# A change to a kernel

A Trainium2 kernel in raw Bass. Each change is traced through the code before it is run; then its result is given, and at the end why.

## The inputs

From the reference program:

~~~python
kernel_name = 'mk_conv_seq_d1_conv_nchw16_fcec8b'
_drawn_inputs = setup_inputs
def setup_inputs(seed: int = 0):
    np.random.seed(seed)
    _w = jnp.asarray
    def _rec_inputs():
        import jax
        import jax.numpy as jnp
        _gk = jax.random.key(seed)
        x = -0.003879 + 1.002 * jax.random.normal(jax.random.fold_in(_gk, 1), (1, 16, 88, 88), jnp.float32)
        return x
    x = _rec_inputs()
    def _L0_conv_setup():
        import jax, jax.numpy as jnp
        import numpy as np
        NMEM, NSEQ, C, WF, HF = (30, 16, 256, 22, 22)
        WL, HL = (88, 88)
        ALPHA = 20.0
        def _bilinear(x, size):
            return jax.image.resize(x, x.shape[:-2] + tuple(size), method='bilinear', antialias=False)
        key = jax.random.key(seed)
        k1, k2, k3, k4 = jax.random.split(key, 4)
        return {'test_scores': jax.random.normal(k1, (1, NSEQ, WL, HL), jnp.float32), 'train_labels': jax.random.uniform(k2, (NMEM, NSEQ, WL, HL), jnp.float32), 'test_feat': jax.random.normal(k3, (1, NSEQ, C, WF, HF), jnp.float32), 'train_feats': jax.random.normal(k4, (NMEM, NSEQ, C, WF, HF), jnp.float32), 'softmax_temp': jnp.full((1,), 50.0, jnp.float32)}
    _L0_conv_all = _L0_conv_setup()
    _L0_conv_in = {k: v for k, v in _L0_conv_all.items() if k in ('train_labels', 'test_feat', 'train_feats', 'softmax_temp', )}
    del _L0_conv_all
    return {
        "x": x,
        "L0_conv_train_labels": _L0_conv_in["train_labels"],
        "L0_conv_test_feat": _L0_conv_in["test_feat"],
        "L0_conv_train_feats": _L0_conv_in["train_feats"],
        "L0_conv_softmax_temp": _L0_conv_in["softmax_temp"],
    }
def setup_inputs(seed=0):
    import zlib
    import numpy as np
    out = dict(_drawn_inputs(seed))
    spreads = {}
    factors = {'L0_conv_train_labels': 6.938, 'L0_conv_test_feat': 6.713, 'L0_conv_train_feats': 6.945}
    for name, (base, spread) in spreads.items():
        noise = np.random.default_rng([zlib.crc32(name.encode()), seed]).standard_normal(out[name].shape)
        drawn = base * np.exp(spread * noise) if base else spread * noise
        out[name] = jnp.asarray(drawn.astype(out[name].dtype))
    for name, factor in factors.items():
        out[name] = (out[name] * factor).astype(out[name].dtype)
    return out
~~~

## The kernel

This version passes the check below.

~~~python
from contextlib import ExitStack
import concourse.bass as bass
from concourse import mybir
ALU = mybir.AluOpType
ACT = mybir.ActivationFunctionType
AX = mybir.AxisListType
F32 = mybir.dt.float32
F32R = mybir.dt.float32r
I32 = mybir.dt.int32
BF16 = mybir.dt.bfloat16
P = 128
NMEM, NSEQ, C, WF, HF = 30, 16, 256, 22, 22
WL, HL = 88, 88
PIX = WF * HF
CC = C // P
KT = 4
KP = PIX // KT
ZC = 32
U = 6
BODIES = NMEM // U
PAIRS = NMEM * NSEQ
SLOT = NMEM + 1
NCOL = NSEQ * SLOT
COLS = 32 + NCOL
DIV = 7
AHEAD = U - 1
ROWS = NMEM // 2
WIN = 5
WP = WIN * WF
WINDOWS = [4 * w for w in range(5)] + [HF - WIN]
UPS = 4
VAR = 16 + 2
ALPHA = 20.0
LIMIT = 64.0
STEPS = 3
RSQ = 3 + 3 * STEPS
MAGIC = 0x5F3759DF
def upsampling():
    import numpy as np
    def line(n_in, n_out):
        w = np.zeros((n_in, n_out), np.float32)
        for o in range(n_out):
            at = (o + 0.5) * n_in / n_out - 0.5
            lo = int(np.floor(at))
            for i, f in ((lo, 1 - (at - lo)), (lo + 1, at - lo)):
                w[min(max(i, 0), n_in - 1), o] += f
        return w
    rows = line(WF, WL)
    up = np.zeros((WIN, WF, VAR, WL), np.float32)
    for k in range(16):
        v, f = k // UPS, (k % UPS + 0.5) / UPS
        up[v, :, k] = (1 - f) * rows
        up[v + 1, :, k] = f * rows
    up[0, :, 16] = rows
    up[WIN - 1, :, 17] = rows
    return up.reshape(WP, VAR * WL)
def selector():
    import numpy as np
    s = np.zeros((KT, ZC // 2, 2, 2, ZC // 2), np.float32)
    for r in range(ZC // 2):
        for d in range(2):
            s[:, r, d, d, r] = 1.0
    return s.reshape(P, ZC)
GROUPS = 22
def groups(eng, work):
    with eng.Fori(0, 5) as w:
        for v in range(4):
            work(w * 4 + v, v % 2, [(0, w * 16 + (2 + 4 * v), 4)])
    work(20, 0, [(0, 82, 4)])
    work(21, 1, [(0, 0, 2), (2, 86, 2)])
def build(nc, x, labels, test_feat, train_feats, temp, c_ident, c_sel, c_up, out):
    with ExitStack() as ctx:
        def sb(name, shape, dt=F32):
            return ctx.enter_context(nc.sbuf_tensor(name, shape, dt))
        def sem(name):
            return ctx.enter_context(nc.semaphore(name))
        raw_all = sb("raw_all", [P, U, CC, PIX])
        raw = [raw_all[:, s] for s in range(U)]
        hi = [sb(f"hi{s}", [P, CC, PIX], F32R) for s in range(U)]
        lo = [sb(f"lo{s}", [P, CC, PIX], F32R) for s in range(U)]
        sq = [sb(f"sq{s}", [P, CC, PIX]) for s in range(2)]
        sumsq = [sb(f"sumsq{s}", [P, 2, KT, P]) for s in range(U // 2)]
        norms = sb("norms", [P, 2 * KT, 32])
        seed = sb("seed", [P, 2 * KT])
        root_a = sb("root_a", [P, 2 * KT])
        root_b = sb("root_b", [P, 2 * KT])
        rk = [sb(f"rk{s}", [P, 2 * KT]) for s in range(U // 2)]
        prob = [sb(f"prob{s}", [KP, KT, PIX]) for s in range(2)]
        z_all = sb("z_all", [KP, ROWS * 258])
        z_rows = z_all[:, :].rearrange("p (r x) -> p r x", r=ROWS)
        z_labels = z_rows[:, :, 0:256:ZC].rearrange("p r (b t) -> p r b t", b=2)
        z = [sb(f"z{s}", [KP, KT * ZC]) for s in range(2)]
        lab_raw = sb("lab_raw", [2 * 32, WF // 2, 2, HL])
        lab_rows = sb("lab_rows", [2 * 32, WF // 2, HF, 2])
        lab_down = sb("lab_down", [2 * 32, PIX // 2])
        lab = sb("lab", [KP, NMEM, KT])
        te_raw = sb("te_raw", [P, CC, PIX])
        te_sq = sb("te_sq", [P, CC, PIX])
        te_ss = sb("te_ss", [P, KT, P])
        te_norms = sb("te_norms", [P, KT, 32])
        te_rk = sb("te_rk", [P, KT])
        te_diag = sb("te_diag", [KP, KT, KP])
        te_hi = sb("te_hi", [P, 2 * CC * PIX], F32R)
        te_lo = sb("te_lo", [P, 2 * CC * PIX], F32R)
        sums = [sb(f"sums{g}", [P, PIX]) for g in range(2)]
        rden = sb("rden", [WP, 6, 2, ROWS])
        dev = sb("dev", [WP, 6, SLOT])
        dsum = sb("dsum", [WP, 6])
        down_hi = sb("down_hi", [WP, 6, COLS], F32R)
        down_lo = sb("down_lo", [WP, 6, COLS], F32R)
        up = sb("up", [WP, VAR, WL], F32R)
        ident = sb("ident", [P, P])
        ones = sb("ones", [P, P])
        sel = sb("sel", [P, ZC])
        tempc = sb("tempc", [P, 1])
        zeros = sb("zeros", [P, 512], BF16)
        bias = sb("bias", [P, 1])
        hot = sb("hot", [1, 1], I32)
        tops = sb("tops", [KP, 2, PIX])
        top = sb("top", [KP, PIX])
        flat = raw_all[:, :, :, :].rearrange("p u c k -> p (u c k)")
        up32 = flat[0:WP, 0:VAR * WL].rearrange("p (v y) -> p v y", v=VAR)
        at = VAR * WL
        xin, mean, var = (
            flat[0:WL, at + NSEQ * HL * b:at + NSEQ * HL * (b + 1)].rearrange("p (n x) -> p n x", x=HL)
            for b in range(3)
        )
        xm = z_all[0:WL, 0:NSEQ * HL]
        up_sq = [prob[b][0:WL, :, 0:PAIRS].rearrange("p j (n m) -> p j n m", m=NMEM) for b in range(2)]
        psum = [ctx.enter_context(nc.psum_tensor(f"banks{h}", [P, 4, 512], F32)) for h in range(2)]
        s_bank = [psum[0][:, t] for t in range(KT)]
        n_bank, pv_bank, m_bank = psum[1][:, 0], (psum[1][:, 1], psum[1][:, 2]), psum[1][:, 3]
        const_in, lab_in, te_in, x_in = sem("const_in"), sem("lab_in"), sem("te_in"), sem("x_in")
        tr_in = [sem(f"tr_in{s}") for s in range(U)]
        inited = sem("inited")
        lab_sum, lab_turned, lab_kept = sem("lab_sum"), sem("lab_turned"), sem("lab_kept")
        squared, rounded, rest, added = sem("squared"), sem("rounded"), sem("rest"), sem("added")
        normed, root = sem("normed"), sem("root")
        scored, exped, z_built, z_ready, weighed = (sem(k) for k in ("scored", "exped", "z_built", "z_ready", "weighed"))
        kept, gathered, divided = sem("kept"), sem("gathered"), sem("divided")
        te_squared, te_added, te_normed, te_diaged, te_spread = (
            sem(k) for k in ("te_squared", "te_added", "te_normed", "te_diaged", "te_spread"))
        te_root, te_scaled, te_rounded, te_ready = (sem(k) for k in ("te_root", "te_scaled", "te_rounded", "te_ready"))
        up_ready, upped, up_squared, up_read, up_reduced = (
            sem(k) for k in ("up_ready", "upped", "up_squared", "up_read", "up_reduced"))
        hot_ready, scaled, maxed, reduced, lowered = (sem(k) for k in ("hot_ready", "scaled", "maxed", "reduced", "lowered"))
        tail, tail_exp, out_done = sem("tail"), sem("tail_exp"), sem("out_done")
        tr_v = train_feats.rearrange("m n (p c) h w -> m n p c (h w)", c=CC)
        te_v = test_feat.rearrange("o n (p c) h w -> (o n) p c (h w)", c=CC)
        lab_v = labels.rearrange("m n (h y r) x -> n h m y r x", h=2, r=UPS)
        def tiles_of(ap):
            return ap.rearrange("p (t k) -> p t k", t=KT)
        def flat_of(ap):
            return ap.rearrange("p n x -> p (n x)")
        def te_part(part, n, c):
            return part[:, bass.ds(n % 2 * (CC * PIX) + c * PIX, PIX)]
        def either(eng, sequences):
            eng.wait_ge(hot_ready, 1)
            is_hot = eng.value_load(hot[0:1, 0:1], min_val=0, max_val=1)
            with eng.If(is_hot == 0):
                sequences(guarded=False)
            with eng.Else():
                sequences(guarded=True)
        block = ctx.enter_context(nc.Block())
        @block.sync
        def _(sp):
            def labels_of(n):
                for h in range(2):
                    sp.dma_start(lab_raw[32 * h:32 * h + NMEM, :, :, :], lab_v[n, h, :, :, 1:3, :]).then_inc(lab_in, 16)
            def next_test(n):
                sp.dma_start(te_raw[:, :, :], te_v[n]).then_inc(te_in, 16)
                labels_of(n)
            sp.dma_start(te_raw[:, :, :], te_v[0]).then_inc(te_in, 16)
            for u in range(2):
                sp.dma_start(raw[u], tr_v[u, 0]).then_inc(tr_in[u], 16)
            sp.dma_start(ident[:, :], c_ident).then_inc(const_in, 16)
            sp.dma_start(sel[:, :], c_sel).then_inc(const_in, 16)
            sp.dma_start(tempc[:, :], temp.rearrange("(o t) -> o t", o=1).broadcast_to((P, 1))).then_inc(const_in, 16)
            sp.wait_ge(inited, 1)
            labels_of(0)
            for u in range(2, U):
                sp.dma_start(raw[u], tr_v[u, 0]).then_inc(tr_in[u], 16)
            def refill(q, m, n, u):
                sp.wait_ge(squared, q - U + 1)
                sp.wait_ge(rounded, q - U + 1)
                sp.wait_ge(rest, q - U + 1)
                sp.dma_start(raw[u], tr_v[m, n]).then_inc(tr_in[u], 16)
            def bodies(n, i0):
                with sp.Fori(i0, BODIES) as i:
                    for u in range(U):
                        refill(n * NMEM + i * U + u, i * U + u, n, u)
            def test_free(n):
                sp.wait_ge(te_scaled, n * CC)
                sp.wait_ge(lab_sum, n * 2)
            test_free(1)
            next_test(1)
            bodies(0, 1)
            with sp.Fori(1, NSEQ - 1) as n:
                test_free(n + 1)
                next_test(n + 1)
                bodies(n, 0)
            test_free(NSEQ)
            next_test(0)
            bodies(NSEQ - 1, 0)
            for u in range(AHEAD):
                refill(PAIRS + u, u, 0, u)
            sp.wait_ge(squared, PAIRS + AHEAD)
            sp.wait_ge(rounded, PAIRS + AHEAD)
            sp.wait_ge(rest, PAIRS + AHEAD)
            sp.dma_start(up32, c_up.rearrange("p (v y) -> p v y", v=VAR)).then_inc(x_in, 16)
            sp.dma_start(xin, x.rearrange("o n y x -> y (o n) x")).then_inc(x_in, 16)
            sp.wait_ge(tail, 4)
            sp.dma_start(out.rearrange("o n y x -> y (o n) x"), var).then_inc(out_done, 16)
            sp.wait_ge(out_done, 16)
        @block.scalar
        def _(act):
            act.sem_inc(exped, KT)
            def prepare(q, s, loads, late=True):
                act.wait_ge(tr_in[s], loads * 16)
                if late or q >= 2:
                    act.wait_ge(added, q - 1)
                act.activation(sq[s % 2][:, :, :], raw[s], ACT.Square).then_inc(squared, 1)
                if late:
                    act.wait_ge(scored, (q - U + 2) * KT)
                act.copy(hi[s][:, :, :], raw[s]).then_inc(rounded, 1)
            def exps(q, duo, u, tiles):
                if 0 in tiles:
                    act.wait_ge(root, (duo + 1) * RSQ)
                    act.wait_ge(weighed, q + 1)
                for t in tiles:
                    act.wait_ge(scored, q * KT + (KT + t + 1))
                    act.activation(prob[u % 2][:, t, :], s_bank[t][0:KP, 0:PIX], ACT.Exp,
                                   scale=rk[u // 2][0:KP, (u % 2) * KT + t:(u % 2) * KT + t + 1]).then_inc(exped, 1)
            def guarded_exps(q, duo, u):
                act.wait_ge(root, (duo + 1) * RSQ)
                act.wait_ge(weighed, q + 1)
                for t in range(KT):
                    act.wait_ge(scored, q * KT + (KT + t + 1))
                    act.activation(prob[u % 2][:, t, :], s_bank[t][0:KP, 0:PIX], ACT.Copy,
                                   scale=rk[u // 2][0:KP, (u % 2) * KT + t:(u % 2) * KT + t + 1]).then_inc(scaled, 1)
                for t in range(KT):
                    act.wait_ge(lowered, q * KT + t + 1)
                    act.activation(prob[u % 2][:, t, :], prob[u % 2][:, t, :], ACT.Exp).then_inc(exped, 1)
            def square_test(n):
                act.wait_ge(te_in, n * 16 + 16)
                act.activation(te_sq[:, :, :], te_raw[:, :, :], ACT.Square).then_inc(te_squared, 1)
            def body(n, i, first, guarded):
                for u in range(U):
                    q = n * NMEM + i * U + u
                    duo = n * (NMEM // 2) + i * (U // 2) + u // 2
                    if not guarded:
                        exps(q, duo, u, (0, 1))
                    prepare(q + AHEAD, (u + AHEAD) % U, n * BODIES + i + ((u + AHEAD) // U + 1))
                    if guarded:
                        guarded_exps(q, duo, u)
                    else:
                        exps(q, duo, u, (2, 3))
                    if first and u == 0:
                        act.wait_ge(te_ready, n + 1)
                        square_test(n + 1)
            square_test(0)
            for q in range(AHEAD):
                prepare(q, q, 1, late=False)
            def sequences(guarded):
                with act.Fori(0, NSEQ) as n:
                    body(n, 0, True, guarded)
                    with act.Fori(1, BODIES) as i:
                        body(n, i, False, guarded)
            either(act, sequences)
            def read_up(g, h, pieces):
                act.wait_ge(upped, g + 1)
                act.wait_ge(up_reduced, g + 1)
                cols = psum[h][0:WL, :, 0:NCOL].rearrange("p j (n m) -> p j n m", m=SLOT)
                act.activation(up_sq[h], cols[:, :, :, 0:NMEM], ACT.Square).then_inc(up_squared, 1)
                for j0, x0, k in pieces:
                    last = act.copy(mean[:, :, bass.ds(x0, k)].rearrange("p n x -> p x n"), cols[:, j0:j0 + k, :, NMEM])
                last.then_inc(up_read, 1)
            act.wait_ge(x_in, 32)
            act.copy(up[:, :, :], up32).then_inc(up_ready, 1)
            act.sem_inc(up_read, 2)
            act.wait_ge(weighed, PAIRS + 2)
            groups(act, read_up)
            act.wait_ge(tail, 2)
            act.activation(xm, xm, ACT.Exp, scale=ALPHA, bias=bias[0:WL, 0:1]).then_inc(tail_exp, 1)
        @block.gpsimd
        def _(pool):
            pool.memset(lab_raw[:, :, :, :], 0.0).then_inc(inited, 1)
            pool.memset(ones[:, :], 1.0).then_inc(inited, 1)
            for s in range(U // 2):
                pool.memset(sumsq[s][:, :, :, :], 1.0).then_inc(inited, 1)
            pool.memset(te_ss[:, :, :], 1.0).then_inc(inited, 1)
            pool.memset(zeros[:, :], 0.0).then_inc(inited, 1)
            for g in range(2):
                pool.memset(sums[g][:, :], 1.0).then_inc(inited, 1)
            pool.memset(z_all[:, :], 0.0).then_inc(inited, 1)
            pool.memset(bias[:, :], -ALPHA).then_inc(inited, 1)
            pool.wait_ge(inited, 11)
            pool.memset(z_rows[:, :, 1:257:ZC], 1.0).then_inc(inited, 1)
            pool.sem_inc(z_ready, 1)
            def sequences(guarded):
                with pool.Fori(0, NSEQ) as n:
                    with pool.Fori(0, BODIES) as i:
                        pool.wait_ge(z_built, n + 1)
                        for u in range(U):
                            q = n * NMEM + i * U + u
                            if guarded:
                                pool.wait_ge(maxed, q * 3 + 3)
                            pool.wait_ge(weighed, q + 1)
                            pool.tensor_copy(z[u % 2][:, :], z_all[:, bass.ds((i * U + u) * (KT * ZC), KT * ZC)]).then_inc(z_ready, 1)
                            if guarded:
                                pool.partition_all_reduce(top[:, :], tops[:, 0, :], KP, bass.bass_isa.ReduceOp.max).then_inc(reduced, 1)
            either(pool, sequences)
        @block.vector
        def _(dve):
            def newton(r, a, b, square, out, s, base):
                bits = r.bitcast(I32)
                dve.tensor_scalar(bits, square.bitcast(I32), 1, None, ALU.arith_shift_right).then_inc(s, 1)
                dve.wait_ge(s, base + 1)
                dve.tensor_scalar(bits, bits, -1.0, float(MAGIC), ALU.mult, ALU.add).then_inc(s, 1)
                for k in range(STEPS):
                    at = base + (2 + 3 * k)
                    dve.wait_ge(s, at)
                    dve.tensor_tensor(a, r, r, ALU.mult).then_inc(s, 1)
                    dve.wait_ge(s, at + 1)
                    dve.scalar_tensor_tensor(out=b, in0=a, scalar=-0.5, in1=square, op0=ALU.mult, op1=ALU.mult).then_inc(s, 1)
                    dve.wait_ge(s, at + 2)
                    dve.scalar_tensor_tensor(out=out if k == STEPS - 1 else r, in0=b, scalar=1.5, in1=r,
                                             op0=ALU.add, op1=ALU.mult).then_inc(s, 1)
            def prepare(q, s, late=True):
                dve.wait_ge(squared, q + 1)
                dve.tensor_tensor(sumsq[s // 2][:, s % 2, :, 0:KP], tiles_of(sq[s % 2][:, 0, :]), tiles_of(sq[s % 2][:, 1, :]),
                                  ALU.add).then_inc(added, 1)
                dve.wait_ge(rounded, q + 1)
                dve.tensor_tensor(lo[s][:, :, :], raw[s], hi[s][:, :, :].bitcast(F32), ALU.subtract).then_inc(rest, 1)
            def roots(duo, s, late=True):
                dve.wait_ge(normed, duo + 1)
                dve.transpose(norms[:, :, :].rearrange("p a b -> p (a b)"), n_bank[:, 0:2 * P]).then_inc(root, 1)
                dve.wait_ge(root, duo * RSQ + 1)
                if late:
                    dve.wait_ge(exped, (duo - U // 2) * (2 * KT) + (2 * KT + KT))
                newton(seed[:, :], root_a[:, :], root_b[:, :], norms[:, :, 0], rk[s][:, :], root, duo * RSQ + 1)
            def add_labels(n):
                dve.wait_ge(lab_in, n * 32 + 32)
                mid = lab_raw[:, :, :, :].rearrange("p y r (x q) -> p y r x q", q=UPS)
                dve.tensor_tensor(lab_rows[:, :, :, :], mid[:, :, 0, :, 1:3], mid[:, :, 1, :, 1:3], ALU.add).then_inc(lab_sum, 1)
                dve.wait_ge(lab_sum, n * 2 + 1)
                dve.tensor_tensor(lab_down[:, :].rearrange("p (y x) -> p y x", x=HF), lab_rows[:, :, :, 0], lab_rows[:, :, :, 1],
                                  ALU.add).then_inc(lab_sum, 1)
            def keep_labels(n):
                dve.wait_ge(lab_turned, n + 1)
                dve.tensor_scalar(lab[:, :, :].rearrange("p m (h a) -> p a h m", h=2),
                                  m_bank[0:KP, 0:2 * 64].rearrange("p (a h m) -> p a h m", a=2, h=2)[:, :, :, 0:NMEM], 0.25, None,
                                  ALU.mult).then_inc(lab_kept, 1)
            def add_test(n):
                dve.wait_ge(te_squared, n + 1)
                dve.tensor_tensor(te_ss[:, :, 0:KP], tiles_of(te_sq[:, 0, :]), tiles_of(te_sq[:, 1, :]), ALU.add).then_inc(te_added, 1)
            def root_test(n):
                dve.wait_ge(te_normed, n + 1)
                dve.transpose(te_norms[:, :, :].rearrange("p a b -> p (a b)"), m_bank[:, 0:P]).then_inc(te_root, 1)
                dve.wait_ge(te_root, n * RSQ + 1)
                newton(seed[:, 0:KT], root_a[:, 0:KT], root_b[:, 0:KT], te_norms[:, :, 0], te_rk[:, :], te_root, n * RSQ + 1)
                dve.wait_ge(te_root, n * RSQ + RSQ)
                for t in range(KT):
                    dve.tensor_scalar(te_diag[:, t, :], ident[0:KP, 0:KP], te_rk[0:KP, t:t + 1], None, ALU.mult).then_inc(te_diaged, 1)
            def scale_test(n):
                dve.wait_ge(te_spread, n + 1)
                for c in range(CC):
                    dve.scalar_tensor_tensor(out=te_sq[:, c, :].rearrange("p (x y) -> p x y", x=HF),
                                             in0=te_raw[:, c, :].rearrange("p (y x) -> p x y", y=WF),
                                             scalar=tempc[:, 0:1],
                                             in1=m_bank[:, 0:PIX].rearrange("p (y x) -> p x y", y=WF),
                                             op0=ALU.mult, op1=ALU.mult).then_inc(te_scaled, 1)
                dve.wait_ge(te_scaled, n * CC + CC)
                at = n % 2 * (CC * PIX)
                whole = te_sq[:, :, :].rearrange("p c k -> p (c k)")
                dve.tensor_copy(te_hi[:, bass.ds(at, CC * PIX)], whole).then_inc(te_rounded, 1)
                dve.wait_ge(te_rounded, n + 1)
                dve.tensor_tensor(te_lo[:, bass.ds(at, CC * PIX)], whole, te_hi[:, :].bitcast(F32)[:, bass.ds(at, CC * PIX)],
                                  ALU.subtract).then_inc(te_ready, 1)
            def divide(n):
                dve.wait_ge(gathered, n + 1)
                quot = m_bank[0:WP, 0:12 * ZC].rearrange("p (w g d r) -> p w g d r", w=6, g=2, d=2)
                each = dev[:, :, 0:NMEM]
                dve.reciprocal(rden[:, :, :, :], quot[:, :, :, 1, 0:ROWS]).then_inc(divided, 1)
                dve.wait_ge(divided, n * DIV + 1)
                dve.tensor_tensor(each.rearrange("p w (g r) -> p w g r", g=2), quot[:, :, :, 0, 0:ROWS], rden[:, :, :, :],
                                  ALU.mult).then_inc(divided, 1)
                dve.wait_ge(divided, n * DIV + 2)
                dve.tensor_reduce(dsum[:, :], each, AX.X, ALU.add).then_inc(divided, 1)
                dve.wait_ge(divided, n * DIV + 3)
                dve.tensor_scalar(dev[:, :, NMEM], dsum[:, :], 1.0 / NMEM, None, ALU.mult).then_inc(divided, 1)
                dve.wait_ge(divided, n * DIV + 4)
                dve.tensor_tensor(each, each, dev[:, :, NMEM:SLOT].broadcast_to((WP, 6, NMEM)), ALU.subtract).then_inc(divided, 1)
                dve.wait_ge(divided, n * DIV + 5)
                slot = bass.ds(n * SLOT + 1, SLOT)
                dve.tensor_copy(down_hi[:, :, slot], dev[:, :, :]).then_inc(divided, 1)
                dve.wait_ge(divided, n * DIV + 6)
                dve.tensor_tensor(down_lo[:, :, slot], dev[:, :, :], down_hi[:, :, :].bitcast(F32)[:, :, slot],
                                  ALU.subtract).then_inc(divided, 1)
            def lower(q, u):
                p = prob[u % 2]
                dve.wait_ge(scaled, q * KT + KT)
                dve.tensor_tensor(tops[:, 0, :], p[:, 0, :], p[:, 1, :], ALU.max).then_inc(maxed, 1)
                dve.tensor_tensor(tops[:, 1, :], p[:, 2, :], p[:, 3, :], ALU.max).then_inc(maxed, 1)
                dve.wait_ge(maxed, q * 3 + 2)
                dve.tensor_tensor(tops[:, 0, :], tops[:, 0, :], tops[:, 1, :], ALU.max).then_inc(maxed, 1)
                dve.wait_ge(reduced, q + 1)
                for t in range(KT):
                    dve.tensor_tensor(p[:, t, :], p[:, t, :], top[:, :], ALU.subtract).then_inc(lowered, 1)
            def body(n, i, first, guarded):
                for u in range(U):
                    if first and u == 0:
                        dve.wait_ge(lab_kept, n + 1)
                        dve.wait_ge(z_ready, n * NMEM + 1)
                        dve.tensor_copy(z_labels, lab[:, :, :].rearrange("p (r b) t -> p r b t", b=2)).then_inc(z_built, 1)
                    if first and u == 1:
                        divide(n)
                        add_labels(n + 1)
                    if first and u == 2:
                        add_test(n + 1)
                    if first and u == 3:
                        dve.wait_ge(z_built, n + 1)
                        keep_labels(n + 1)
                    if first and u == 4:
                        root_test(n + 1)
                    if first and u == 5:
                        scale_test(n + 1)
                    v = u + AHEAD
                    prepare(n * NMEM + i * U + v, v % U)
                    if u % 2:
                        roots(n * (NMEM // 2) + i * (U // 2) + (u + 3) // 2, (u + 3) % U // 2)
                    if guarded:
                        lower(n * NMEM + i * U + u, u)
            dve.sem_inc(kept, 2)
            dve.wait_ge(inited, 12)
            add_test(0)
            prepare(0, 0, late=False)
            dve.wait_ge(const_in, 48)
            dve.tensor_scalar(hot[:, :], tempc[0:1, :], tempc[0:1, 0:1], LIMIT * LIMIT, ALU.mult, ALU.is_gt).then_inc(hot_ready, 1)
            root_test(0)
            prepare(1, 1, late=False)
            roots(0, 0, late=False)
            scale_test(0)
            prepare(2, 2, late=False)
            add_labels(0)
            prepare(3, 3, late=False)
            roots(1, 1, late=False)
            keep_labels(0)
            prepare(4, 4, late=False)
            def sequences(guarded):
                with dve.Fori(0, NSEQ) as n:
                    body(n, 0, True, guarded)
                    with dve.Fori(1, BODIES) as i:
                        body(n, i, False, guarded)
                    dve.wait_ge(weighed, n * NMEM + (NMEM + 2))
                    dve.wait_ge(gathered, n + 1)
                    for g in range(2):
                        dve.tensor_copy(sums[g][:, :], pv_bank[g][:, 0:PIX]).then_inc(kept, 1)
            either(dve, sequences)
            divide(NSEQ)
            def reduce(g, h, pieces):
                dve.wait_ge(up_squared, g + 1)
                for j0, x0, k in pieces:
                    last = dve.tensor_reduce(var[:, :, bass.ds(x0, k)].rearrange("p n x -> p x n"), up_sq[h][:, j0:j0 + k], AX.X,
                                             ALU.add)
                last.then_inc(up_reduced, 1)
            dve.sem_inc(up_reduced, 2)
            groups(dve, reduce)
            dve.wait_ge(up_reduced, GROUPS + 2)
            dve.wait_ge(z_ready, PAIRS + 1)
            dve.tensor_scalar(xm, flat_of(var), 1.0 / (NMEM - 1), 1.0, ALU.mult, ALU.add).then_inc(tail, 1)
            dve.wait_ge(tail, 1)
            dve.reciprocal(xm, xm).then_inc(tail, 1)
            dve.wait_ge(tail_exp, 1)
            dve.wait_ge(up_read, GROUPS + 2)
            dve.tensor_tensor(xm, xm, flat_of(mean), ALU.mult).then_inc(tail, 1)
            dve.wait_ge(tail, 3)
            dve.tensor_tensor(flat_of(var), xm, flat_of(xin), ALU.add).then_inc(tail, 1)
        @block.tensor
        def _(pe):
            pe.sem_inc(weighed, 2)
            pe.sem_inc(scored, KT)
            def norm(duo, s):
                pe.wait_ge(added, duo * 2 + 2)
                if not (isinstance(duo, int) and duo == 0):
                    pe.wait_ge(root, (duo - 1) * RSQ + 1)
                for g in range(4):
                    mm = pe.matmul(n_bank[32 * g:32 * g + 32, 0:2 * P], ones[:, 0:32], sumsq[s][:, :, :, 32 * g:32 * g + 32],
                                   start=True, stop=True)
                mm.then_inc(normed, 1)
            def scores(q, n, s, t):
                if t == 0:
                    pe.wait_ge(rest, q + 1)
                pe.wait_ge(exped, q * KT + (t + 1))
                for k, (part, c, te) in enumerate([(hi, 0, te_hi), (hi, 0, te_lo), (hi, 1, te_hi), (hi, 1, te_lo),
                                                   (lo, 0, te_hi), (lo, 1, te_hi)]):
                    mm = pe.matmul(s_bank[t][0:KP, 0:PIX], part[s][:, c, t * KP:(t + 1) * KP], te_part(te, n, c),
                                   start=(k == 0), stop=(k == 5))
                mm.then_inc(scored, 1)
            def weigh(q, u):
                pe.wait_ge(z_ready, q + 2)
                pe.wait_ge(exped, q * KT + 2 * KT)
                for t in range(KT):
                    mm = pe.matmul(pv_bank[u % 2][32 * t:32 * t + 32, 0:PIX], z[u % 2][:, t * ZC:(t + 1) * ZC], prob[u % 2][:, t, :],
                                   start=False, stop=False, skip_group_check=True)
                mm.then_inc(weighed, 1)
            def clear(n):
                pe.wait_ge(kept, n * 2 + 2)
                for g in range(2):
                    for t in range(KT):
                        pe.matmul(pv_bank[g][32 * t:32 * t + 32, 0:PIX], zeros[0:KP, 0:32], zeros[0:KP, 0:PIX],
                                  start=True, stop=False, skip_group_check=True)
            def gather(n):
                pe.wait_ge(kept, n * 2 + 2)
                pe.wait_ge(te_scaled, n * CC + CC)
                pe.wait_ge(lab_kept, n + 1)
                for w in range(6):
                    for g in range(2):
                        at = (2 * w + g) * ZC
                        mm = pe.matmul(m_bank[0:WP, at:at + ZC], sums[g][:, WINDOWS[w] * WF:WINDOWS[w] * WF + WP], sel[:, :],
                                       start=True, stop=True)
                mm.then_inc(gathered, 1)
            def turn_labels(n):
                pe.wait_ge(lab_sum, n * 2 + 2)
                for a in range(2):
                    mm = pe.matmul(m_bank[0:KP, a * 64:a * 64 + 62], lab_down[0:62, a * KP:(a + 1) * KP], ident[0:62, 0:62],
                                   start=True, stop=True)
                mm.then_inc(lab_turned, 1)
            def norm_test(n):
                pe.wait_ge(te_added, n + 1)
                if not (isinstance(n, int) and n == 0):
                    pe.wait_ge(lab_kept, n + 1)
                for g in range(4):
                    mm = pe.matmul(m_bank[32 * g:32 * g + 32, 0:P], ones[:, 0:32], te_ss[:, :, 32 * g:32 * g + 32],
                                   start=True, stop=True)
                mm.then_inc(te_normed, 1)
            def spread_test(n):
                pe.wait_ge(te_diaged, n * KT + KT)
                pe.matmul(m_bank[:, 0:PIX], ones[0:KP, :], te_diag[:, :, :].rearrange("p t k -> p (t k)"),
                          start=True, stop=True).then_inc(te_spread, 1)
            def body(n, i, first):
                for u in range(U):
                    q = n * NMEM + i * U + u
                    scores(q, n, u, 0)
                    scores(q, n, u, 1)
                    if u or not first:
                        weigh(n * NMEM + i * U + (u - 1), (u - 1) % U)
                    if u % 2:
                        norm(n * (NMEM // 2) + i * (U // 2) + (u + 3) // 2, (u + 3) % U // 2)
                    scores(q, n, u, 2)
                    scores(q, n, u, 3)
                    if first and u == 0:
                        clear(n)
                        gather(n)
                    if first and u == 2:
                        pe.wait_ge(divided, n * DIV + 2)
                        turn_labels(n + 1)
                    if first and u == 3:
                        norm_test(n + 1)
                    if first and u == 4:
                        spread_test(n + 1)
            pe.wait_ge(inited, 12)
            norm_test(0)
            norm(0, 0)
            pe.wait_ge(const_in, 48)
            spread_test(0)
            norm(1, 1)
            pe.wait_ge(te_scaled, CC)
            turn_labels(0)
            with pe.Fori(0, NSEQ) as n:
                pe.wait_ge(te_ready, n + 1)
                body(n, 0, first=True)
                with pe.Fori(1, BODIES) as i:
                    body(n, i, first=False)
                weigh(n * NMEM + (NMEM - 1), U - 1)
            gather(NSEQ)
            def upsample(g, h, jobs):
                pe.wait_ge(up_read, g + 1)
                for j, (w, k) in enumerate(jobs):
                    pe.matmul(psum[h][0:WL, j, 0:NCOL], up[:, k, :], down_hi[:, w, 32:COLS], start=True, stop=False)
                    mm = pe.matmul(psum[h][0:WL, j, 0:NCOL], up[:, k, :], down_lo[:, w, 32:COLS], start=False, stop=True)
                mm.then_inc(upped, 1)
            pe.wait_ge(exped, PAIRS * KT + KT)
            pe.wait_ge(up_ready, 1)
            pe.wait_ge(divided, (NSEQ + 1) * DIV)
            with pe.Fori(0, 5) as w:
                for v in range(4):
                    upsample(w * 4 + v, v % 2, [(w, 4 * v + k) for k in range(4)])
            upsample(20, 0, [(5, 12 + k) for k in range(4)])
            upsample(21, 1, [(0, 16), (0, 16), (5, 17), (5, 17)])
_INS = ["x", "L0_conv_train_labels", "L0_conv_test_feat", "L0_conv_train_feats", "L0_conv_softmax_temp"]
def kernel(**inputs):
    import numpy as np
    import concourse.bacc as bacc
    from concourse.bass_utils import run_bass_kernel_spmd
    nc = bacc.Bacc("TRN2", target_bir_lowering=False, num_devices=1)
    arrays = {name: np.ascontiguousarray(inputs[name]) for name in _INS}
    arrays |= {"c_ident": np.eye(P, dtype=np.float32), "c_sel": selector(), "c_up": upsampling()}
    args = [nc.dram_tensor(name, a.shape, mybir.dt.from_np(a.dtype), kind="ExternalInput").ap() for name, a in arrays.items()]
    out = nc.dram_tensor("out", (1, NSEQ, WL, HL), F32, kind="ExternalOutput").ap()
    build(nc, *args, out)
    r = run_bass_kernel_spmd(nc, [arrays], core_ids=[0])
    return r.results[0]["out"]
~~~

## The check

Each version is built for the chip and then run in the instruction-level simulator with its race detector on. The run must end, and the outputs must be finite and agree with the reference within bounds. A version can fail by a data race, a semaphore race, a deadlock, NaN or inf, wrong values, a read of memory that it has not written, or a refusal by the build. The simulator fills memory that was never written with NaN and refuses most reads of bytes that still belong to an earlier tile. The race detector takes semaphore waits and drains, with what follows from them, as order. Queue order serves between TensorE's matmuls and transposes, except in the row-tile case below; on another engine it does not order a compute instruction's write after an earlier compute instruction's read, whatever the distance. It also counts as data races, when nothing orders them, two engines on one PSUM bank and 32-partition quadrant, reads included; two matmuls from different row tiles of one tiling mode into one bank and quadrant; and two Pool instructions in which different Q7 cores both read or both write the same 16 partitions, the cores being counted from each operand's start partition. A wait on an engine's compute instruction covers its earlier compute instructions. Most reads of SBUF or PSUM bytes last written under another tensor's name are refused, padding included.

## Change 1, to the kernel above

~~~diff
--- before.py
+++ after.py
@@ -22,7 +22,7 @@
 SLOT = NMEM + 1
 NCOL = NSEQ * SLOT
 COLS = 32 + NCOL
-DIV = 7
+DIV = 2 + 6
 AHEAD = U - 1
 ROWS = NMEM // 2
 WIN = 5
@@ -56,11 +56,11 @@
     return up.reshape(WP, VAR * WL)
 def selector():
     import numpy as np
-    s = np.zeros((KT, ZC // 2, 2, 2, ZC // 2), np.float32)
-    for r in range(ZC // 2):
+    s = np.zeros((KT, ZC // 2, 2, 2, ZC), np.float32)
+    for out in range(ZC):
         for d in range(2):
-            s[:, r, d, d, r] = 1.0
-    return s.reshape(P, ZC)
+            s[:, out if out < ROWS else 0, d, d, out] = 1.0
+    return s.reshape(P, 2 * ZC)
 GROUPS = 22
 def groups(eng, work):
     with eng.Fori(0, 5) as w:
@@ -103,7 +103,8 @@
         te_hi = sb("te_hi", [P, 2 * CC * PIX], F32R)
         te_lo = sb("te_lo", [P, 2 * CC * PIX], F32R)
         sums = [sb(f"sums{g}", [P, PIX]) for g in range(2)]
-        rden = sb("rden", [WP, 6, 2, ROWS])
+        rden = sb("rden", [2 * ZC, PIX])
+        quot = sb("quot", [2 * ZC, PIX])
         dev = sb("dev", [WP, 6, SLOT])
         dsum = sb("dsum", [WP, 6])
         down_hi = sb("down_hi", [WP, 6, COLS], F32R)
@@ -111,7 +112,7 @@
         up = sb("up", [WP, VAR, WL], F32R)
         ident = sb("ident", [P, P])
         ones = sb("ones", [P, P])
-        sel = sb("sel", [P, ZC])
+        sel = sb("sel", [P, 2 * ZC])
         tempc = sb("tempc", [P, 1])
         zeros = sb("zeros", [P, 512], BF16)
         bias = sb("bias", [P, 1])
@@ -137,7 +138,7 @@
         squared, rounded, rest, added = sem("squared"), sem("rounded"), sem("rest"), sem("added")
         normed, root = sem("normed"), sem("root")
         scored, exped, z_built, z_ready, weighed = (sem(k) for k in ("scored", "exped", "z_built", "z_ready", "weighed"))
-        kept, gathered, divided = sem("kept"), sem("gathered"), sem("divided")
+        kept, gathered, quot_turned, divided = (sem(k) for k in ("kept", "gathered", "quot_turned", "divided"))
         te_squared, te_added, te_normed, te_diaged, te_spread = (
             sem(k) for k in ("te_squared", "te_added", "te_normed", "te_diaged", "te_spread"))
         te_root, te_scaled, te_rounded, te_ready = (sem(k) for k in ("te_root", "te_scaled", "te_rounded", "te_ready"))
@@ -176,7 +177,7 @@
             sp.dma_start(ident[:, :], c_ident).then_inc(const_in, 16)
             sp.dma_start(sel[:, :], c_sel).then_inc(const_in, 16)
             sp.dma_start(tempc[:, :], temp.rearrange("(o t) -> o t", o=1).broadcast_to((P, 1))).then_inc(const_in, 16)
-            sp.wait_ge(inited, 1)
+            sp.wait_ge(inited, 4)
             labels_of(0)
             for u in range(2, U):
                 sp.dma_start(raw[u], tr_v[u, 0]).then_inc(tr_in[u], 16)
@@ -284,17 +285,18 @@
             act.activation(xm, xm, ACT.Exp, scale=ALPHA, bias=bias[0:WL, 0:1]).then_inc(tail_exp, 1)
         @block.gpsimd
         def _(pool):
+            pool.memset(te_ss[:, :, :], 1.0).then_inc(inited, 1)
+            pool.memset(sumsq[0][:, :, :, :], 1.0).then_inc(inited, 1)
+            pool.memset(ones[:, :], 1.0).then_inc(inited, 1)
             pool.memset(lab_raw[:, :, :, :], 0.0).then_inc(inited, 1)
-            pool.memset(ones[:, :], 1.0).then_inc(inited, 1)
-            for s in range(U // 2):
+            for s in range(1, U // 2):
                 pool.memset(sumsq[s][:, :, :, :], 1.0).then_inc(inited, 1)
-            pool.memset(te_ss[:, :, :], 1.0).then_inc(inited, 1)
+            pool.memset(z_all[:, :], 0.0).then_inc(inited, 1)
             pool.memset(zeros[:, :], 0.0).then_inc(inited, 1)
             for g in range(2):
                 pool.memset(sums[g][:, :], 1.0).then_inc(inited, 1)
-            pool.memset(z_all[:, :], 0.0).then_inc(inited, 1)
             pool.memset(bias[:, :], -ALPHA).then_inc(inited, 1)
-            pool.wait_ge(inited, 11)
+            pool.wait_ge(inited, 7)
             pool.memset(z_rows[:, :, 1:257:ZC], 1.0).then_inc(inited, 1)
             pool.sem_inc(z_ready, 1)
             def sequences(guarded):
@@ -379,22 +381,24 @@
                                   ALU.subtract).then_inc(te_ready, 1)
             def divide(n):
                 dve.wait_ge(gathered, n + 1)
-                quot = m_bank[0:WP, 0:12 * ZC].rearrange("p (w g d r) -> p w g d r", w=6, g=2, d=2)
+                dve.reciprocal(rden[:, :], m_bank[2 * ZC:P, 0:PIX]).then_inc(divided, 1)
+                dve.wait_ge(divided, n * DIV + 1)
+                dve.tensor_tensor(quot[:, :], m_bank[0:2 * ZC, 0:PIX], rden[:, :], ALU.mult).then_inc(divided, 1)
+            def centre(n):
                 each = dev[:, :, 0:NMEM]
-                dve.reciprocal(rden[:, :, :, :], quot[:, :, :, 1, 0:ROWS]).then_inc(divided, 1)
-                dve.wait_ge(divided, n * DIV + 1)
-                dve.tensor_tensor(each.rearrange("p w (g r) -> p w g r", g=2), quot[:, :, :, 0, 0:ROWS], rden[:, :, :, :],
-                                  ALU.mult).then_inc(divided, 1)
-                dve.wait_ge(divided, n * DIV + 2)
+                dve.wait_ge(quot_turned, n + 1)
+                dve.tensor_copy(each.rearrange("p w (g r) -> p w g r", g=2),
+                                m_bank[0:WP, 0:12 * ZC].rearrange("p (w g r) -> p w g r", w=6, g=2)[:, :, :, 0:ROWS]).then_inc(divided, 1)
+                dve.wait_ge(divided, n * DIV + 3)
                 dve.tensor_reduce(dsum[:, :], each, AX.X, ALU.add).then_inc(divided, 1)
-                dve.wait_ge(divided, n * DIV + 3)
+                dve.wait_ge(divided, n * DIV + 4)
                 dve.tensor_scalar(dev[:, :, NMEM], dsum[:, :], 1.0 / NMEM, None, ALU.mult).then_inc(divided, 1)
-                dve.wait_ge(divided, n * DIV + 4)
+                dve.wait_ge(divided, n * DIV + 5)
                 dve.tensor_tensor(each, each, dev[:, :, NMEM:SLOT].broadcast_to((WP, 6, NMEM)), ALU.subtract).then_inc(divided, 1)
-                dve.wait_ge(divided, n * DIV + 5)
+                dve.wait_ge(divided, n * DIV + 6)
                 slot = bass.ds(n * SLOT + 1, SLOT)
                 dve.tensor_copy(down_hi[:, :, slot], dev[:, :, :]).then_inc(divided, 1)
-                dve.wait_ge(divided, n * DIV + 6)
+                dve.wait_ge(divided, n * DIV + 7)
                 dve.tensor_tensor(down_lo[:, :, slot], dev[:, :, :], down_hi[:, :, :].bitcast(F32)[:, :, slot],
                                   ALU.subtract).then_inc(divided, 1)
             def lower(q, u):
@@ -419,12 +423,12 @@
                     if first and u == 2:
                         add_test(n + 1)
                     if first and u == 3:
+                        centre(n)
+                    if first and u == 4:
                         dve.wait_ge(z_built, n + 1)
                         keep_labels(n + 1)
-                    if first and u == 4:
+                    if first and u == 5:
                         root_test(n + 1)
-                    if first and u == 5:
-                        scale_test(n + 1)
                     v = u + AHEAD
                     prepare(n * NMEM + i * U + v, v % U)
                     if u % 2:
@@ -432,8 +436,9 @@
                     if guarded:
                         lower(n * NMEM + i * U + u, u)
             dve.sem_inc(kept, 2)
-            dve.wait_ge(inited, 12)
+            dve.wait_ge(inited, 1)
             add_test(0)
+            dve.wait_ge(inited, 2)
             prepare(0, 0, late=False)
             dve.wait_ge(const_in, 48)
             dve.tensor_scalar(hot[:, :], tempc[0:1, :], tempc[0:1, 0:1], LIMIT * LIMIT, ALU.mult, ALU.is_gt).then_inc(hot_ready, 1)
@@ -441,15 +446,18 @@
             prepare(1, 1, late=False)
             roots(0, 0, late=False)
             scale_test(0)
+            dve.wait_ge(inited, 6)
             prepare(2, 2, late=False)
             add_labels(0)
             prepare(3, 3, late=False)
             roots(1, 1, late=False)
             keep_labels(0)
             prepare(4, 4, late=False)
+            dve.wait_ge(inited, 12)
             def sequences(guarded):
                 with dve.Fori(0, NSEQ) as n:
                     body(n, 0, True, guarded)
+                    scale_test(n + 1)
                     with dve.Fori(1, BODIES) as i:
                         body(n, i, False, guarded)
                     dve.wait_ge(weighed, n * NMEM + (NMEM + 2))
@@ -458,6 +466,7 @@
                         dve.tensor_copy(sums[g][:, :], pv_bank[g][:, 0:PIX]).then_inc(kept, 1)
             either(dve, sequences)
             divide(NSEQ)
+            centre(NSEQ)
             def reduce(g, h, pieces):
                 dve.wait_ge(up_squared, g + 1)
                 for j0, x0, k in pieces:
@@ -513,13 +522,17 @@
             def gather(n):
                 pe.wait_ge(kept, n * 2 + 2)
                 pe.wait_ge(te_scaled, n * CC + CC)
-                pe.wait_ge(lab_kept, n + 1)
+                for d in range(2):
+                    for g in range(2):
+                        at = 2 * ZC * d + ZC * g
+                        mm = pe.matmul(m_bank[at:at + ZC, 0:PIX], sel[:, ZC * d:ZC * d + ZC], sums[g][:, :], start=True, stop=True)
+                mm.then_inc(gathered, 1)
+            def turn_quotients(n):
+                pe.wait_ge(divided, n * DIV + 2)
                 for w in range(6):
-                    for g in range(2):
-                        at = (2 * w + g) * ZC
-                        mm = pe.matmul(m_bank[0:WP, at:at + ZC], sums[g][:, WINDOWS[w] * WF:WINDOWS[w] * WF + WP], sel[:, :],
-                                       start=True, stop=True)
-                mm.then_inc(gathered, 1)
+                    mm = pe.transpose(m_bank[0:WP, 2 * ZC * w:2 * ZC * w + 2 * ZC], quot[:, WINDOWS[w] * WF:WINDOWS[w] * WF + WP],
+                                      ident[0:2 * ZC, 0:2 * ZC])
+                mm.then_inc(quot_turned, 1)
             def turn_labels(n):
                 pe.wait_ge(lab_sum, n * 2 + 2)
                 for a in range(2):
@@ -553,13 +566,15 @@
                         clear(n)
                         gather(n)
                     if first and u == 2:
-                        pe.wait_ge(divided, n * DIV + 2)
+                        turn_quotients(n)
+                    if first and u == 3:
+                        pe.wait_ge(divided, n * DIV + 3)
                         turn_labels(n + 1)
-                    if first and u == 3:
+                    if first and u == 4:
                         norm_test(n + 1)
-                    if first and u == 4:
+                    if first and u == 5:
                         spread_test(n + 1)
-            pe.wait_ge(inited, 12)
+            pe.wait_ge(inited, 3)
             norm_test(0)
             norm(0, 0)
             pe.wait_ge(const_in, 48)
@@ -567,6 +582,7 @@
             norm(1, 1)
             pe.wait_ge(te_scaled, CC)
             turn_labels(0)
+            pe.wait_ge(inited, 12)
             with pe.Fori(0, NSEQ) as n:
                 pe.wait_ge(te_ready, n + 1)
                 body(n, 0, first=True)
@@ -574,6 +590,7 @@
                     body(n, i, first=False)
                 weigh(n * NMEM + (NMEM - 1), U - 1)
             gather(NSEQ)
+            turn_quotients(NSEQ)
             def upsample(g, h, jobs):
                 pe.wait_ge(up_read, g + 1)
                 for j, (w, k) in enumerate(jobs):
~~~

### Trace

1. Hunks in diff order.
- `DIV` becomes 8.
- `selector()` becomes `[P, 64]`, with `sel` to match.
- `rden` becomes `[64, PIX]`, and `quot` `[64, PIX]` is new.
- `quot_turned` is a new semaphore.
- The SP wait on `inited` rises from 1 to 4.
- Pool memsets are reordered, and Pool waits on 7 instead of 11.
- `divide` is split into `divide` (2 increments) and `centre` (6).
- DVE slots move: `centre` u=3, `keep_labels` u=4, `root_test` u=5, `scale_test` after the first body.
- DVE start waits become 1, 2, 6, 12.
- `gather` loses its wait on `lab_kept` and now writes all 128 partitions of `m_bank`; `turn_quotients` is added.
- PE slots move, and the PE start waits become 3 and 12.

2. Do the `inited` counts name the right memsets? The order is te_ss 1, sumsq0 2, ones 3, lab_raw 4, sumsq1 5, sumsq2 6, z_all 7, zeros 8, sums0 9, sums1 10, bias 11, z_rows 12. All increments come from Pool, and a wait covers earlier ones. SP waits 4 before `labels_of(0)`: lab_raw is cleared. Pool waits 7 before `z_rows`: z_all is cleared. All these memsets start at partition 0, so no two Q7 cores share partitions.

3. DVE start: `add_test(0)` writes te_ss after 1, `prepare(0)` and `prepare(1)` write sumsq0 after 2, and `prepare(2..4)` write sumsq1 and sumsq2 after 6. PE start: `norm_test(0)` reads ones and te_ss after 3. `norm(1,1)` reads sumsq1 padding (memset 5); it waits `added` 4, which follows the DVE wait on 6. `z_labels` is written after DVE's 12. The loop's use of zeros and sums follows PE's 12. These counts hold.

4. Selector: partition 32t+2r+dd, column 32d+out. For out 0..14, r=out; for 15..31, r=0. `z` puts label r at column 2r and the one at 2r+1, so d=0 gives numerators and d=1 denominators. Spare rows copy row 0, so no reciprocal of zero appears. At n=0 `sums` is all ones, the denominator is 4, and the result is finite.

5. Shapes of `gather`: at = 64d+32g gives 0, 32, 64, 96, each `[32, 484]` fp32, 1936 bytes, inside one bank. Column starts are multiples of 32, and all four use 128 rows, so there is one row tile. `divide` reads `m_bank[64:128]` into `rden[0:64]`, then multiplies `m_bank[0:64]` by `rden`: one PSUM input, one SBUF input, legal for VectorE. Each transpose takes `[64,110]` to `[110,64]` fp32 with identity `[64,64]`; six fill 384 columns. `centre` reads column 64w+32g+r, which matches.

6. Counts in `divided`, n=0: reciprocal 1, product 2, copy 3, sum 4, mean 5, subtract 6, hi 7, lo 8. The waits 1, 3, 4, 5, 6, 7 name the right producers. `turn_quotients` waits 8n+2, `turn_labels(n+1)` waits 8n+3. The last slot, n=16, runs from 497 to 527, and COLS is 528. PE's end wait is 17*8. Is `dev` rewritten before `down_lo` of the previous trip has read it? `quot_turned` follows PE's wait on 8n+2, which covers all earlier DVE work. The rewrite of `quot` follows the previous `centre`'s wait on `quot_turned`.

7. Now the removed line in `gather`: `pe.wait_ge(lab_kept, n + 1)`. Who last reads `m_bank` before each `gather(n)`?
Middle trip, n=7: during n=6 the sequence was gather(6), turn_quotients(6), turn_labels(7), keep_labels(7), norm_test(7) (waits `lab_kept` 8), spread_test(7), scale_test(7). `gather(7)` waits `te_scaled` 16, which is scale_test(7). The wait that remains is enough there. For n=16 it is the same: `scale_test(16)` is in trip 15, and `te_scaled` 34 covers it.

8. First trip, n=0. The start order differs: PE runs norm_test(0), norm(0,0), spread_test(0), norm(1,1), waits `te_scaled` 2, then `turn_labels(0)`. So labels are the last user of `m_bank`, not the scaled test. DVE runs scale_test(0), prepare(2), add_labels(0), prepare(3), roots(1,1), `keep_labels(0)`. That last waits `lab_turned` 1 and reads `m_bank[0:KP, 0:2 * 64]`, then increments `lab_kept`. `gather(0)` writes partitions 0..127, columns 0..483 of that bank.

9. Does any PE wait between `turn_labels(0)` and `gather(0)` follow from `keep_labels(0)`?
- `inited` 12: Pool memsets, which wait on nothing of DVE.
- `te_ready` 1: end of scale_test(0), ahead of keep_labels(0).
- `rest` 1: prepare(0).
- `exped` 1..4: met by `act.sem_inc(exped, KT)` at the start.
- `clear(0)` and `gather(0)` on `kept` 2: met by `dve.sem_inc(kept, 2)` at the start.
- `te_scaled` 2: scale_test(0) again.
- `weigh` and `norm` are skipped at u=0 of the first body.
Earlier PE waits reach at most `added` 4 in norm(1,1), which is prepare(3), still ahead of keep_labels(0). The first later DVE increment PE needs, `rest` 5, comes at u=4. Nothing orders the DVE read before the PE write.

10. Could timing hide it? PE issues 24 score matmuls first while DVE runs the eleven small operations of roots(1,1), so the read may land earlier in time. Between two engines the detector takes only waits and drains, with what follows from them, as order. The Trainium skill's page on PSUM says a TensorE write and a VectorE read in one bank and quadrant must be separated by semaphores, and that the chip does not arbitrate. The suspicion stands, as a data race in `m_bank` on trip 0.

11. Remaining places: deadlock. At the end of DVE's first body, `scale_test(n+1)` waits for PE's u=5 `spread_test`, which needs `te_diaged` from root_test at DVE u=5, issued before it. PE's u=5 scores need `rest` up to 6 of the sequence, already produced. ACT's `square_test(n+1)` at u=0 waits `te_ready` n+1, made before the loop or in the previous trip. `keep_labels` at u=4 follows `turn_labels` at PE u=3, and `norm_test` at PE u=4 waits for it. No cycle appears.

12. Weighing: counts, shapes, selector and ordering for n≥1 hold. The fault is the removed `lab_kept` wait at n=0, where `keep_labels(0)` reads a bank that `gather(0)` overwrites, with no order between them on any schedule. It is met on the first trip, before any output. A data race in PSUM is the forecast.

Verdict before the run: it fails with a data race (chance of passing: 6 in 100).

### Result

The version failed with a data race.

~~~text
PsumBankConflict: PSUM bank conflict (core 0): PE WRITE(banks1) and the earlier DVE READ(banks1) both use PSUM bank 7, partitions 0-31, and nothing orders them: the earlier instruction is DVE instruction #57 and engine PE is only synchronized with DVE instructions through #43.
Prior Instruction I-1904 : DVE TensorScalarPtr wait:S[lab_turned]>=1 out=[dt.float32@lab_set:[[120, 121], [1, 2], [2, 2], [4, 30]]] in=[dt.float32@banks1_set+1536:[[2048, 121], [32, 4], [1, 30]], 0.25] op0=AluOpType.mult reverse0=False op1=AluOpType.bypass reverse1=False apply_transpose=False is_tensor_scalar_addr=False is_scalar_tensor_tensor=False is_tensor_tensor_scan=False negate_second_output=False  update:S[lab_kept]++1
Current Instruction I-3526 :  PE Matmult wait:S[te_scaled]>=R[PE_tmp_3513] out=[dt.float32@banks1_set+1536:[[2048, 32], [1, 484]]] in=[dt.float32@sums0_set:[[484, 128], [1, 484]], dt.float32@sel_set:[[64, 128], [1, 32]]] start_tensor_calc=True stop_tensor_calc=True tile_size=(128, 32) tile_position=(0, 0) 
~~~

## Trying a fix

Steps 8 and 9 of the trace found this. I-1904, DVE #57, is `keep_labels(0)` reading bank 7; I-3526 is the first matmul of `gather`, whose printed wait on `te_scaled` is the one that remains. PE's knowledge of DVE stops at #43. The removed `lab_kept` wait must return.

~~~diff
--- before.py
+++ after.py
@@ -523,4 +523,5 @@
                 pe.wait_ge(kept, n * 2 + 2)
                 pe.wait_ge(te_scaled, n * CC + CC)
+                pe.wait_ge(lab_kept, n + 1)
                 for d in range(2):
                     for g in range(2):
~~~

`lab_kept` reaches 1 only after `keep_labels(0)` has read the bank, so all four matmuls of `gather(0)` follow it. `keep_labels(n)` for later n, 16 included, runs in the previous trip, and its labels were turned before `gather(n)`, so no cycle arises. No space is added. The remaining risk is a second fault in the new transposes, the `divided` counts or the moved start waits; recounting them shows none. Chance of passing: 90 in 100.

The patched version passed the check.

The run confirms that the restored wait closes the race and that no second fault shows in the simulator; the patched version was not run on a chip. The patch cures the fault. On the first trip it holds PE at `gather(0)`, with what PE has queued behind it, until `keep_labels(0)` is done; on later trips `te_scaled` already implies it. "The one that remains" is false: `kept` remains too. "Must return" is false: one wait for `lab_kept` 1 before PE's loop would also order the pair.

## Why change 1 failed

Before the change, `pe.wait_ge(lab_kept, n + 1)` in `gather` protected the bank on the first trip. The rule that decides the case, that two engines on one PSUM bank and quadrant need an ordering, is in the check above and on the Trainium skill's page on PSUM. That page adds that a collision raises `PSUM_COLLISION` and returns wrong data. A chip could also lose the labels to `gather(0)`, depending on timing (not run).

The trace in hindsight. Steps 8 and 9 decided it, and step 7 rightly shows later trips covered by `te_scaled`.

Step 9 is false in "The first later DVE increment PE needs, `rest` 5, comes at u=4": at u=1 `norm` already waits `added` 6, from `prepare(5)`, and `weigh(0)` waits `z_ready` 2, which Pool gives only after `z_built` 1. Both come after `gather(0)`.

Step 10 is false in "eleven small operations of roots(1,1)": the count is twelve, `RSQ` = 3 + 3 * 3.

The patched version differs from the failing one only in the restored wait, so the counts, shapes and selector of steps 2 to 6 and the absence of deadlock in step 11 are borne out in the simulator, for the branch of `either` that these inputs take: a temperature of 50 is below `LIMIT`, so the guarded branch was not run.

To carry over. When a wait is dropped because a later event in the loop implies it, check the first trip separately: setup code before the loop may use the shared memory, here a PSUM bank, in another order, so that the remaining wait no longer covers its last reader.
